# A change to a kernel

A Trainium2 kernel in raw Bass. Each change is traced through the code before it is run; then its result is given, and at the end why.

## The inputs

From the reference program:

~~~python
kernel_name = 'mk_gnn_resnorm_d1_gnn_r32_d9e19a'
~~~

The reference program's inputs, by name, type and shape:

~~~text
x: float32 [3125, 128]
src: int32 [50000]
dst: int32 [50000]
L0_gnn_q1_w: float32 [128, 256]
L0_gnn_q1_b: float32 [256]
L0_gnn_k1_w: float32 [128, 256]
L0_gnn_k1_b: float32 [256]
L0_gnn_v1_w: float32 [128, 256]
L0_gnn_v1_b: float32 [256]
L0_gnn_s1_w: float32 [128, 128]
L0_gnn_s1_b: float32 [128]
L0_gnn_q2_w: float32 [128, 256]
L0_gnn_q2_b: float32 [256]
L0_gnn_k2_w: float32 [128, 256]
L0_gnn_k2_b: float32 [256]
L0_gnn_v2_w: float32 [128, 256]
L0_gnn_v2_b: float32 [256]
L0_gnn_s2_w: float32 [128, 128]
L0_gnn_s2_b: float32 [128]
L0_gnn_lin1_w: float32 [128, 128]
L0_gnn_lin1_b: float32 [128]
L0_gnn_lin2_w: float32 [128, 128]
L0_gnn_lin2_b: float32 [128]
~~~

## The kernel

This version passes the check below. Parts that the changes do not touch are left out, as marked.

~~~python
import concourse.bass as bass
import numpy as np
from concourse import mybir
from concourse.alu_op_type import AluOpType as ALU
from contextlib import ExitStack
P = 128
NODES, EDGES, F, HEADS = 3125, 50000, 128, 2
CHUNKS = -(-EDGES // P)
BINS = -(-NODES // P)
SLOTS = BINS * P
PAD_NODE = SLOTS - 1
FULL = EDGES // P
TAIL = EDGES - FULL * P
CT = -(-CHUNKS // P)
SIZES = (26, 36, 44) + 4 * (48,) + (44, 40, 34)
STARTS = tuple(int(n) for n in np.cumsum((0,) + SIZES))
# ... lines 17 to 22 stand in the diff
DVE_EVERY = 6
TAIL_SLOTS = 24
# ... lines 25 to 31 stand in the diff
T_AHEAD = 2
LATE_ROWS, LATE_DST, LATE_MASKS = 1, 6, 7
NGR = -(-BINS // G)
C1 = F + 1
CW = HEADS * C1
ROW_SETS = -(-NBLK // G)
BIG = 1e30
# ... lines 39 to 45 stand in the diff
    k = min(G, BINS - g * G)
    return g * G, k, k * P
def program(nc, A, out):
    f32, i32, bf16 = mybir.dt.float32, mybir.dt.int32, mybir.dt.bfloat16
    ACT = mybir.ActivationFunctionType
    AX = mybir.AxisListType.X
    x_d, src_d, dst_d = A["x"], A["src"], A["dst"]
    h_d = nc.dram_tensor("h_rows", (SLOTS, F), f32, kind="Internal").ap()
    dl_d = nc.dram_tensor("local_dst_rows", (STEPS, P), bf16, kind="Internal").ap()
    ctx = ExitStack()
    with ctx:
        def sb(name, shape, dt=f32):
            return ctx.enter_context(nc.sbuf_tensor(name, shape, dt))
        def sem(name):
            return ctx.enter_context(nc.semaphore(name))
        x_rows = sb("x_rows", [P, BINS, F])
        xT = sb("xT", [P, SLOTS])
        gathered = sb("gathered", [P, RING, C1])
        table = sb("table", [P, BINS, 3, CW], bf16)
        acc = sb("acc", [P, BINS, CW])
# ... lines 66 to 80 left out
        src_i = tmp([CT, P], i32)
        dst_i = tmp([CT, P], i32)
        src_f = tmp([CT, P])
        dst_f = tmp([CT, P])
        before = tmp([CT, STEPS])
        sel = tmp([CT, STEPS])
        step_f = tmp([STEPS])
        step128 = tmp([STEPS])
        ends = sb("ends", [P, CT, ENDS])
        table_f = table[:, :, :, :].rearrange("p t a c -> p t (a c)").bitcast(f32)
        tmp = lender(table_f[:, 0:MASK_TILE, :].rearrange("p t c -> p (t c)"))
        wq = tmp([2, HEADS * F])
        wk = tmp([2, HEADS * F])
        wqT = tmp([4, F])
        wkT = tmp([4, C1])
        wlin = tmp([2, F])
        bq_wide = tmp([P])
        qk_bias = tmp([2, CW])
        tmp = lender(table_f[:, MASK_TILE:BINS, :].rearrange("p t c -> p (t c)"))
# ... lines 100 to 107 left out
        skip = tmp([BINS, F])
        tmp = lender(table_f[:, MASK_TILE:BINS, :].rearrange("p t c -> p (t c)"))
        h_out = [tmp([G, F]) for _ in range(2)]
        tmp = lender(gathered[:, :, :].rearrange("p s c -> p (s c)"))
        u_n = [tmp([G * HEADS, C1]) for _ in range(2)]
        uT = [tmp([HEADS, G * P]) for _ in range(2)]
        den = tmp([NGR, G * HEADS])
        rden = tmp([NGR, G * HEADS])
        stats = tmp([BINS, 6])
        mv = tmp([BINS, 2])
        vare = tmp([BINS])
        std = tmp([BINS])
        rstd = tmp([BINS])
        shift = tmp([BINS])
        prev_i = sb("prev_i", [P, CT], i32)
        lastbin_i = sb("lastbin_i", [P, CT], i32)
        prevbin_i = sb("prevbin_i", [P, CT], i32)
        chunk_f = sb("chunk_f", [P, CT])
        chunk128 = sb("chunk128", [P, CT])
# ... lines 127 to 135 stand in the diff
        carry_b = sb("carry_b", [2, STEPS])
        seg_f = sb("seg_f", [BLK, NBLK, P], bf16)
        seg_b = sb("seg_b", [BLK, NBLK, P], bf16)
        in_last = sb("in_last", [BLK, NBLK, P], bf16)
        in_first = sb("in_first", [BLK, NBLK, P], bf16)
        first_hot = sb("first_hot", [P, NBLK])
        ident = sb("ident", [P, P])
        ones = sb("ones", [2, P])
        zeros = sb("zeros", [P, CW])
        col_f = sb("col_f", [P, P])
        col_b = sb("col_b", [P, P], bf16)
        ncol_b = sb("ncol_b", [P, P], bf16)
        part_f = sb("part_f", [P, 1])
        wv = sb("wv", [P, 2, HEADS * F])
        wskip = sb("wskip", [P, 2, F])
        bq = sb("bq", [P, 2, HEADS])
        bk = sb("bk", [P, 2, HEADS])
        bias_rows = sb("bias_rows", [BR, 2, G * F])
# ... lines 154 to 157 left out
        dl_bc = sb("dl_bc", [P, 2, BC * P], bf16)
        hot_t = sb("hot_t", [P, 2, BC, P], bf16)
        apart = sb("apart", [P, UN, P], bf16)
        whot = sb("whot", [P, UN, HEADS, P])
# ... lines 162 to 181 left out
        ps = ctx.enter_context(nc.psum_tensor("ps", [P, 8, 512], f32))
        bank_t = [ps[:, i, :] for i in (0, 1, 2)]
        bank_u = [ps[:, i, :] for i in (3, 4, 5)]
        bank_s, bank_r = ps[:, 6, :], ps[:, 7, :]
        bank_x = [ps[:, 0, :], ps[:, 1, :]]
        bank_h1 = ps[:, 2, :]
# ... lines 188 to 194 stand in the diff
        shrink_ready shrink_d_ready factor_mm off_ready off_tp below_ready scan_step acc_clear
        x_tp xT_ready un_ready node_step uT_tp uT0_ready uT1_ready projected rows_read h_tp hT_ready
        skip_mm skip_read
        t_mm part1 left_ready part2 part3 var_ready std_ready shift_ready y_ready y_out""".split()
        S = {n: sem(n) for n in SEMS}
        got = [sem(f"got{k}") for k in range(GQ)]
        h_saved = [sem(f"h_saved{k}") for k in range(2)]
        rows_out = [sem(f"rows_out{k}") for k in range(ROW_SETS)]
# ... lines 203 to 209 stand in the diff
        AHEAD = {"ACT": 2, "DVE": 3}
        SCAN_LINKS = 9
        def chain(eng, s, base=0):
            n = [0]
            def link_(ins):
                n[0] += 1
                ins.then_inc(s, 1)
                eng.wait_ge(s, base + n[0])
            link_.n = n
            return link_
        def rev(t):
# ... lines 221 to 229 stand in the diff
                j = next((j for j in range(NBLK) if 0 <= t - STARTS[j + 1] < S_SLOTS), None)
                k = max((j for j in range(NBLK) if STARTS[j + 1] + S_SLOTS <= t), default=None)
                n = 0
                if k is not None:
                    since, width = t - STARTS[k + 1] - S_SLOTS + 1, (SIZES + (TAIL_SLOTS,))[k + 1]
                    n = min(STARTS[k] + SIZES[k] * since // width, STARTS[k + 1]) - c
                yield (t if t < STEPS else None), ((j, t - STARTS[j + 1]) if j is not None else None), range(c, c + n)
# ... lines 237 to 241 left out
        for a, _, cs in slots():
            for c in cs:
                by_dve[c] = a is None or c % DVE_EVERY == 1
        def made(l, c, dve):
# ... lines 246 to 260 stand in the diff
                for t in range(1, CT):
                    n = min(P, CHUNKS - t * P)
                    sp.dma_start(prev_i[0:n, t:t + 1],
                                 lastcol[t * P - 1:t * P - 1 + n, :]).then_inc(S["edges_in"], 16)
            sp.dma_start(x_rows[:, 0:BINS - 1, :],
                         x_d[0:(BINS - 1) * P, :].rearrange("(t p) f -> p t f", p=P)).then_inc(S["x_in"], 16)
            sp.dma_start(x_rows[0:NODES - (BINS - 1) * P, BINS - 1, :],
                         x_d[(BINS - 1) * P:NODES, :]).then_inc(S["x_in"], 16)
            def store_rows(w):
                sp.wait_ge(S["rb_ready"], w + 1)
                for j in range(G * w, min(G * (w + 1), NBLK)):
                    sp.dma_start(dl_d[STARTS[j]:STARTS[j + 1], :], dl_rb[0:SIZES[j], j, :]).then_inc(rows_out[w], 16)
            store_rows(0)
            dl_flat = dl_d.rearrange("(o s) e -> o (s e)", o=1)
            per_layer = STEPS // BC
            for l in range(2):
                for q in range(per_layer):
# ... lines 278 to 281 left out
                    if n >= 2:
                        sp.wait_ge(S["hot_t_ready"], n - 1)
                    w = BLOCK_OF[(q + 1) * BC - 1] // G
                    if l == 0 and (q == 0 or w != BLOCK_OF[q * BC - 1] // G):
                        sp.wait_ge(rows_out[w], 16 * len(range(G * w, min(G * (w + 1), NBLK))))
                    sp.dma_start(dl_bc[:, n % 2, :],
                                 dl_flat[:, q * BC * P:(q + 1) * BC * P].to_broadcast([P, BC * P])
                                 ).then_inc(dl_in[n % 2], 16)
                if l == 0:
                    for g in range(NGR):
                        t0, k, _ = group(g)
                        sp.wait_ge(S["rows_read"], g + 1)
                        sp.dma_start(h_d.rearrange("(t p) f -> p t f", p=P)[:, t0:t0 + k, :],
                                     h_out[g % 2][:, 0:k, :]).then_inc(h_saved[g % 2], 16)
            for g in range(NGR):
                t0, k, _ = group(g)
                sp.wait_ge(S["y_ready"], g + 1)
                if t0 + k < BINS:
                    sp.dma_start(out[t0 * P:(t0 + k) * P, :].rearrange("(t p) f -> p t f", p=P),
                                 x_rows[:, t0:t0 + k, :]).then_inc(S["y_out"], 16)
                else:
                    assert k == 1
                    sp.dma_start(out[t0 * P:NODES, :], x_rows[0:NODES - t0 * P, t0, :]).then_inc(S["y_out"], 16)
# ... lines 305 to 352 stand in the diff
                        return A[f"L0_gnn_{NAMES[n][l]}_b"]
                    for n, t in enumerate((bq, bk)):
                        act.dma_start(t[:, l, :], bias(n).rearrange("(h k) -> k h", h=HEADS)).then_inc(S["weights_in"], 16)
                    for t in range(G):
                        act.dma_start(bias_rows[HEADS * t:HEADS * (t + 1), l, t * F:(t + 1) * F],
                                      bias(2).rearrange("(h k) -> h k", h=HEADS)).then_inc(S["weights_in"], 16)
                    for n in (3, 4):
                        act.dma_start(bias_rows[BR - 5 + n:BR - 4 + n, l, :].rearrange("o (t k) -> o t k", t=G),
                                      bias(n).rearrange("(o a k) -> o a k", o=1, a=1).to_broadcast([1, G, F])
                                      ).then_inc(S["weights_in"], 16)
            for m in range(4):
                act.wait_ge(S["weights_tp"], m + 1)
                nc.scalar.copy(wqT[:, m, :], bank_t[m % 2][:, 0:F])
                nc.scalar.copy(wkT[:, m, 0:F], bank_t[m % 2][:, F:2 * F]).then_inc(S["weights_tp_copied"], 1)
            def row_set(w):
                act.wait_ge(S["prep_copied"], w + 3)
# ... lines 369 to 371 left out
            for m in range(4):
                l, h = divmod(m, 2)
                act.wait_ge(S["qk_mm"], m + 1)
                nc.scalar.mul(qk[:, l, h * C1:(h + 1) * C1], bank_u[m % 2][:, 0:C1], F ** -0.5)
                nc.scalar.mul(qk_bias[:, l, h * C1:(h + 1) * C1], bank_u[m % 2][:, 256:256 + C1],
                              F ** -0.5).then_inc(S["qk_ready"], 1)
# ... lines 378 to 381 left out
            def split(l, k):
                n = l * BINS + k
                if k < BINS:
# ... lines 385 to 396 left out
            def scan(l, j, piece):
                s, r = l * NBLK + j, SIZES[j]
                if piece == 0:
                    act.wait_ge(S["row_tp"], s + 1)
                    nc.scalar.copy(a_row[0:r, :, :].rearrange("p h e -> p (h e)"),
                                   bank_s[0:r, 0:2 * P]).then_inc(S["row_ready"], 1)
# ... lines 403 to 406 left out
                if piece == 8:
                    act.wait_ge(S["off_tp"], s + 1)
                    nc.scalar.copy(below[:, j % 2, :, 0:r], bank_s[:, 256:256 + 2 * r].rearrange("p (h e) -> p h e", h=HEADS)
                                   ).then_inc(S["below_ready"], 1)
            def far_apart(l, c):
                if l * STEPS + c >= UN:
                    act.wait_ge(S["whot_ready"], l * STEPS + c - UN + 1)
                nc.scalar.activation(apart[:, c % UN, :], col_b[:, :], ACT.Square,
                                     bias=ndl_e[:, c:c + 1]).then_inc(S["apart_act"], 1)
            def weigh(l, c):
# ... lines 417 to 423 left out
                if n >= UN:
                    act.wait_ge(S["u_ready"], n - UN + 1)
                for h in range(HEADS):
                    o = c - STARTS[j]
                    last = nc.scalar.activation(whot[:, c % UN, h, :], apart[:, c % UN, :], ACT.Exp, scale=FAR,
                                                bias=below[:, j % 2, h, o:o + 1])
                last.then_inc(S["whot_ready"], 1)
            for l in range(2):
                for k in range(T_AHEAD + 1):
                    split(l, k)
                for t, (a, s, cs) in enumerate(slots()):
# ... lines 435 to 438 left out
                    if a is not None and a + T_AHEAD + 1 <= BINS:
                        split(l, a + T_AHEAD + 1)
                    k = None if a is None else a - LATE_MASKS - 2
                    if k is not None and 0 <= k < BINS:
# ... lines 443 to 445 left out
                    if s is not None:
# ... lines 447 to 452 left out
                for g in range(NGR + 3):
# ... lines 454 to 468 left out
                    if l == 1 and 2 <= g < NGR + 2:
                        t0, k, _ = group(g - 2)
                        act.wait_ge(S["var_ready"], g - 1)
                        nc.scalar.activation(std[:, t0:t0 + k], vare[:, t0:t0 + k], ACT.Sqrt).then_inc(S["std_ready"], 1)
                    if l == 1 and g >= 3:
                        t0, k, _ = group(g - 3)
                        act.wait_ge(S["shift_ready"], g - 2)
                        for t in range(t0, t0 + k):
                            last = nc.scalar.activation(x_rows[:, t, :], x_rows[:, t, :], ACT.Identity,
                                                        scale=rstd[:, t:t + 1], bias=shift[:, t:t + 1])
                        last.then_inc(S["y_ready"], 1)
# ... lines 480 to 492 stand in the diff
                else:
                    for j in range(G * (r - 2), min(G * (r - 1), NBLK)):
                        for t in range(CT):
                            last = nc.tensor.matmul(b[0:SIZES[j], (j % G) * P:(j % G + 1) * P],
                                                    sel[:, t, STARTS[j]:STARTS[j + 1]], dst_f[:, t, :],
                                                    start=(t == 0), stop=(t == CT - 1))
                last.then_inc(S["prep_mm"], 1)
            def x_tiles(g):
                t0, k, w = group(g)
                if g >= 2:
                    pe.wait_ge(S["xT_ready"], g - 1)
                for t in range(k):
# ... lines 505 to 512 stand in the diff
                if m >= 2:
                    pe.wait_ge(S["weights_tp_copied"], m - 1)
                nc.tensor.transpose(bank_t[m % 2][:, 0:F], wq[:, l, h * F:(h + 1) * F], ident[:, :])
                nc.tensor.transpose(bank_t[m % 2][:, F:2 * F], wk[:, l, h * F:(h + 1) * F],
                                    ident[:, :]).then_inc(S["weights_tp"], 1)
# ... lines 518 to 528 left out
            pe.wait_ge(S["x_in"], 32)
            for g in range(NGR):
                x_tiles(g)
            def late_prepare(a):
# ... lines 533 to 535 left out
                if a == LATE_DST - 1:
                    prepare(PREP - 1)
                if a == LATE_MASKS:
                    pe.wait_ge(S["prep_copied"], PREP)
                    nc.tensor.matmul(bank_r[:, 0:STEPS], ones[0:1, :], firsts[0:1], start=True, stop=True
                                     ).then_inc(S["first_mm"], 1)
            def make_t(l, k):
                n = l * BINS + k
# ... lines 544 to 556 left out
            def make_skip(l, g):
                t0, k, _ = group(g)
# ... lines 559 to 565 left out
            def step_t(l, t, b):
                n = l * STEPS + t
                if t % BC == 0:
                    pe.wait_ge(S["hot_t_ready"], n // BC + 1)
                if n >= NB:
                    pe.wait_ge(S["alpha_ready"], n - NB + 1)
                for part in range(3):
                    last = nc.tensor.matmul(bank_t[n % NB][:, 0:CW], hot_t[:, n // BC % 2, t % BC, :],
# ... lines 574 to 587 stand in the diff
                if piece == 0:
                    pe.wait_ge(S["alpha_ready"], l * STEPS + STARTS[j + 1])
                    for h in range(HEADS):
                        last = nc.tensor.transpose(bank_s[0:r, h * P:(h + 1) * P], alpha[:, j % 2, h, 0:r], ident[:, :])
                    last.then_inc(S["row_tp"], 1)
                if piece == 2:
                    pe.wait_ge(S["m_end_ready"], s + 1)
                    for n in range(2):
                        last = nc.tensor.transpose(bank_r[0:2, n * 64:n * 64 + r], m_end[0:r, 2 * n:2 * n + 2],
                                                   ident[0:r, 0:r])
                    last.then_inc(S["m_end_tp"], 1)
                if piece == 4:
                    pe.wait_ge(S["link_m_ready"], s + 1)
                    for n in range(2):
                        last = nc.tensor.transpose(bank_r[0:r, 256 + 2 * n:258 + 2 * n], link_m[:, n, 0:r],
                                                   ident[0:2, 0:2])
                    last.then_inc(S["link_tp"], 1)
                if piece == 6:
                    pe.wait_ge(S["shrink_d_ready"], s + 1)
                    nc.tensor.matmul(bank_r[:, 300:302], ones[:, :], shrink_d[:, :],
                                     start=True, stop=True).then_inc(S["factor_mm"], 1)
                if piece == 7:
                    pe.wait_ge(S["off_ready"], s + 1)
                    for h in range(HEADS):
                        last = nc.tensor.transpose(bank_s[:, 256 + h * r:256 + (h + 1) * r], a_off[0:r, h, :],
                                                   ident[0:r, 0:r])
                    last.then_inc(S["off_tp"], 1)
            for l in range(2):
                for k in range(T_AHEAD + 2):
                    make_t(l, k)
                b = {}
                for t, (a, s, cs) in enumerate(slots()):
                    if l == 0:
                        late_prepare(a)
                    if a is not None:
# ... lines 623 to 637 stand in the diff
                    if g < NGR:
                        t0, k, w = group(g)
                        m = l * NGR + g
                        if g == 0:
                            pe.wait_ge(S["skip_read"], (l + 1) * NGR)
# ... lines 643 to 646 left out
                        nc.tensor.transpose(bank_w[0:k * HEADS, g % 2 * P:(g % 2 + 1) * P],
                                            u_n[g % 2][:, 0:k * HEADS, F], ident[:, :])
                        for h in range(HEADS):
                            for t in range(k):
                                last = nc.tensor.transpose((bank_x[g % 2], bank_h1)[h][:, t * P:(t + 1) * P],
                                                           u_n[g % 2][:, t * HEADS + h, 0:F], ident[:, :])
                        last.then_inc(S["uT_tp"], 1)
                    if 1 <= g <= NGR:
# ... lines 655 to 663 left out
                        for t in range(k):
                            o = bank_p[q % 2][:, t * P:(t + 1) * P]
                            for h in range(HEADS):
                                last = nc.tensor.matmul(o, uT[q % 2][:, h, t * P:(t + 1) * P],
                                                        wv[:, l, h * F:(h + 1) * F], start=False,
                                                        stop=(t == k - 1 and h == HEADS - 1))
                        last.then_inc(S["projected"], 1)
                    if l == 0 and g >= 2:
# ... lines 672 to 676 left out
                        for t in range(k):
                            last = nc.tensor.transpose(bank_b[:, t * P:(t + 1) * P], h_out[q % 2][:, t, :], ident[:, :])
                        last.then_inc(S["h_tp"], 1)
        @block.vector
        def _(dve):
# ... lines 682 to 709 stand in the diff
            last.then_inc(S["sel_ready"], 1)
            V.tensor_copy(col_b[:, :], col_f[:, :])
            V.tensor_scalar(ncol_b[:, :], col_f[:, :], -1.0, None, ALU.mult)
            V.memset(ones[:, :], 1.0)
            V.memset(run_b[:, :], -BIG)
# ... lines 715 to 729 stand in the diff
                dve.wait_ge(S["prep_mm"], w + 3)
                for j in range(G * w, min(G * (w + 1), NBLK)):
                    last = V.tensor_scalar(dl_r[0:SIZES[j], j, :],
                                           banks[w % 2][0:SIZES[j], (j % G) * P:(j % G + 1) * P],
                                           part128[0:SIZES[j], 0:1], float(STARTS[j] * P), ALU.subtract, ALU.subtract)
                copied(2 + w, last)
# ... lines 736 to 740 left out
            V.tensor_tensor(wskip[:, :, :], wskip[:, :, :], wlin[:, :, :], ALU.add)
            dve.wait_ge(S["qk_ready"], 4)
            step(V.tensor_copy(bias3[0:65, :, :], qk_bias[0:65]))
            step(V.tensor_tensor(qk_bias[0:65], qk_bias[0:65], bias3[0:65, :, :], ALU.subtract))
            V.tensor_copy(bias3[32:33, :, :], qk_bias[32:33])
            step(V.tensor_copy(bias3[64:65, :, :], qk_bias[64:65]))
            step(V.tensor_tensor(qk_bias[64:65], qk_bias[64:65], bias3[64:65, :, :], ALU.subtract))
            V.tensor_copy(bias3[64:65, :, :], qk_bias[64:65]).then_inc(S["bias_ready"], 1)
            def split(l, k):
                n = l * BINS + k
                if k < BINS:
# ... lines 752 to 760 left out
            def penalty(o, i):
                return V.tensor_scalar(o, i, 1.0, BIG, ALU.subtract, ALU.mult)
            def masks():
                V.tensor_tensor(same[:, :, 0:P - 1], dl_r[:, :, 1:P], dl_r[:, :, 0:P - 1], ALU.is_equal)
                V.tensor_tensor(in_last[:, :, :], dl_r, dl_r[:, :, P - 1:P].to_broadcast([BLK, NBLK, P]), ALU.is_equal)
                V.tensor_tensor(in_first[:, :, :], dl_r, dl_r[:, :, 0:1].to_broadcast([BLK, NBLK, P]), ALU.is_equal)
                V.tensor_tensor(link[:, 1:STEPS], lasts[:, 0:STEPS - 1], firsts[:, 1:STEPS], ALU.is_equal)
                step(V.tensor_tensor(single, firsts, lasts, ALU.is_equal))
# ... lines 769 to 771 left out
                V.tensor_tensor(carry_f[:, :], link[:, 0:STEPS], single, ALU.mult)
                step(V.tensor_tensor(joined, link[:, 1:STEPS + 1], single, ALU.mult))
# ... lines 774 to 776 left out
                step(penalty(carry_b[:, :], rev(joined)))
            def first_hots():
                dve.wait_ge(S["first_mm"], 1)
                for j in range(NBLK):
                    last = V.tensor_scalar(first_hot[:, j:j + 1], bank_r[:, STARTS[j]:STARTS[j] + 1], part_f[:, 0:1], None,
                                           ALU.is_equal)
                last.then_inc(S["masks_ready"], 1)
            def late_prepare(a):
# ... lines 785 to 787 left out
                if a == LATE_DST:
                    dve.wait_ge(S["prep_mm"], PREP)
                    copied(PREP - 1, V.tensor_tensor(ndl_e[:, :], step128, banks[(PREP - 1) % 2][:, 0:STEPS],
                                                     ALU.subtract))
                if a == LATE_MASKS:
                    dve.wait_ge(S["prep_copied"], PREP)
                    masks()
                if a == LATE_MASKS + 1:
                    first_hots()
            def one_hot_t(q):
# ... lines 798 to 813 stand in the diff
                n = l * STEPS + c
                if n >= UN:
                    dve.wait_ge(S["whot_ready"], n - UN + 1)
                V.tensor_scalar(apart[:, c % UN, :], ncol_b[:, :], ndl_e[:, c:c + 1], None,
                                ALU.not_equal).then_inc(S["apart_dve"], 1)
            def read_skip(l, g):
# ... lines 820 to 824 left out
                else:
                    rows = x_rows[:, t0:t0 + k, :]
                    V.tensor_tensor(rows, rows, product, ALU.add).then_inc(S["skip_read"], 1)
            def step_add(l, c, b):
                n = l * STEPS + c
                if n >= 1:
                    dve.wait_ge(S["u_added"], n)
                dve.wait_ge(S["u_ready"], n + 1)
                bin_acc = acc[:, bass.ds(b, 1), :].rearrange("p o c -> p (o c)")
                V.tensor_tensor(bin_acc, bank_u[n % NB][:, 0:CW], bin_acc, ALU.add).then_inc(S["u_added"], 1)
            def scan(l, j, piece):
                s = l * NBLK + j
                ln = chain(dve, S["scan_step"], s * SCAN_LINKS + {1: 0, 3: 1, 5: 4, 6: 6, 7: 7}.get(piece, 0))
                p0, r = STARTS[j], SIZES[j]
                if piece == 1:
                    dve.wait_ge(S["row_ready"], s + 1)
                    for n, mask in enumerate((in_last, in_first)):
                        last = V.tensor_tensor(a_end[0:r, 2 * n:2 * n + 2, :], a_row[0:r, :, :],
                                               mask[0:r, j:j + 1, :].to_broadcast([r, HEADS, P]), ALU.add)
                    ln(last)
                    V.tensor_reduce(m_end[0:r, :], a_end[0:r, :, :], AX, ALU.max).then_inc(S["m_end_ready"], 1)
                if piece == 3:
                    dve.wait_ge(S["m_end_tp"], s + 1)
                    V.tensor_tensor_scan(run_f[:, 1:r + 1], carry_f[:, p0:p0 + r], bank_r[0:2, 0:r],
                                         run_f[:, 0:1], ALU.add, ALU.max)
                    ln(V.tensor_tensor_scan(rev(run_b[:, BLK - r:BLK]), carry_b[:, STEPS - p0 - r:STEPS - p0],
                                            rev(bank_r[0:2, 64:64 + r]),
                                            -BIG, ALU.add, ALU.max))
                    V.tensor_tensor(link_m[:, 0, 0:r], run_f[:, 0:r], linkneg[:, p0:p0 + r], ALU.add)
                    V.tensor_tensor(link_m[:, 1, 0:r], run_b[:, BLK - r + 1:BLK + 1], linkneg[:, p0 + 1:p0 + r + 1],
                                    ALU.add).then_inc(S["link_m_ready"], 1)
                    ln(V.scalar_tensor_tensor(out=drop[:, 0:1], in0=run_b[:, BLK - r:BLK - r + 1], scalar=run_f[:, 0:1],
                                              in1=run_f[:, 0:1], op0=ALU.max, op1=ALU.subtract))
                    V.tensor_tensor(drop[:, 1:2], drop[:, 0:1], link[:, p0:p0 + 1], ALU.mult).then_inc(S["drop_ready"], 1)
                    ln(V.tensor_copy(run_f[:, 0:1], run_f[:, r:r + 1]))
                if piece == 5:
                    dve.wait_ge(S["link_tp"], s + 1)
                    ln(V.tensor_copy(link_c[0:r, :], bank_r[0:r, 256:260]))
                    dve.wait_ge(S["shrink_ready"], s + 1)
                    V.tensor_scalar(shrink_d[:, :], ident[0:2, 0:2], shrink[:, 0:1], None,
                                    ALU.mult).then_inc(S["shrink_d_ready"], 1)
                    for h in range(HEADS):
                        V.tensor_tensor_scan(max_f[0:r, h, :], seg_f[0:r, j, :], a_row[0:r, h, :],
                                             link_c[0:r, h:h + 1], ALU.add, ALU.max)
                        last = V.tensor_tensor_scan(rev(max_b[0:r, h, :]), seg_b[0:r, j, :], rev(a_row[0:r, h, :]),
                                                    link_c[0:r, 2 + h:3 + h], ALU.add, ALU.max)
# ... lines 871 to 876 left out
                if piece == 7:
                    dve.wait_ge(S["factor_mm"], s + 1)
                    ln(V.tensor_scalar(shrink_1[:, :], bank_r[:, 300:302], 1.0, None, ALU.subtract))
                    V.tensor_scalar(factor[:, :], shrink_1[:, :], first_hot[:, j:j + 1], 1.0,
                                    ALU.mult, ALU.add).then_inc(S["scan_step"], 1)
            def rescale(l, j, b):
                s = l * NBLK + j
                dve.wait_ge(S["scan_step"], (s + 1) * SCAN_LINKS)
                if s > 0:
                    dve.wait_ge(S["u_added"], l * STEPS + STARTS[j])
                for h in range(HEADS):
                    o = acc[:, bass.ds(b, 1), h * C1:(h + 1) * C1].rearrange("p o c -> p (o c)")
                    last = V.tensor_scalar(o, o, factor[:, h:h + 1], None, ALU.mult)
                last.then_inc(S["ends_ready"], 1)
                dve.wait_ge(S["ends_ready"], s + 1)
            step(V.memset(run_f[:, 0:1], -BIG))
            for l in range(2):
                if l == 1:
                    step(V.memset(run_f[:, 0:1], -BIG))
# ... lines 896 to 898 left out
                q0 = l * (STEPS // BC)
                one_hot_t(q0)
                for t, (a, s, cs) in enumerate(slots()):
                    if l == 0:
                        late_prepare(a)
                    if a is not None:
                        if a + T_AHEAD + 1 <= BINS:
# ... lines 906 to 929 stand in the diff
                    t0, k, _ = group(g)
                    m = l * NGR + g
                    sums = acc[:, t0:t0 + k, :].rearrange("p t (h c) -> p (t h) c", h=HEADS)
                    d, r = den[:, g, 0:2 * k], rden[:, g, 0:2 * k]
# ... lines 934 to 936 left out
                    ln(V.tensor_scalar(d, sums[:, :, F], 1e-16, float(HEADS), ALU.add, ALU.mult))
                    ln(V.reciprocal(r, d))
                    V.tensor_tensor(u_n[g % 2][:, 0:2 * k, :], sums,
                                    r.rearrange("p (t o) -> p t o", o=1).to_broadcast([P, 2 * k, C1]),
                                    ALU.mult).then_inc(S["un_ready"], 1)
                normalise(0)
                for g in range(NGR + 3):
# ... lines 944 to 951 left out
                    if 2 <= g < NGR + 2:
# ... lines 953 to 955 left out
                        if l == 0:
# ... lines 957 to 959 left out
                            V.tensor_tensor(h_out[q % 2][:, 0:k, :], skip[:, t0:t0 + k, :],
                                            bank_p[q % 2][:, 0:w].rearrange("p (t f) -> p t f", t=k),
                                            ALU.add).then_inc(S["rows_read"], 1)
                        else:
                            rows = x_rows[:, t0:t0 + k, :]
                            V.tensor_tensor(rows, rows, bank_p[q % 2][:, 0:w].rearrange("p (t f) -> p t f", t=k),
                                            ALU.add).then_inc(S["rows_read"], 1)
# ... lines 967 to 969 left out
                            step(last)
                            for t in range(t0, t0 + k):
                                last = V.bn_aggr(mv[:, t, :], stats[:, t, :])
                            step(last)
                            V.tensor_scalar(vare[:, t0:t0 + k], mv[:, t0:t0 + k, 1], EPS_LN, None,
                                            ALU.add).then_inc(S["var_ready"], 1)
                    if l == 1 and g >= 3:
                        t0, k, _ = group(g - 3)
                        dve.wait_ge(S["std_ready"], g - 2)
                        step(V.reciprocal(rstd[:, t0:t0 + k], std[:, t0:t0 + k]))
                        V.scalar_tensor_tensor(out=shift[:, t0:t0 + k], in0=mv[:, t0:t0 + k, 0], scalar=-1.0,
                                               in1=rstd[:, t0:t0 + k], op0=ALU.mult, op1=ALU.mult
                                               ).then_inc(S["shift_ready"], 1)
_INS = ["x", "src", "dst"] + [f"L0_gnn_{n}_{k}" for n in ("q1", "k1", "v1", "s1", "q2", "k2", "v2", "s2", "lin1", "lin2")
# ... lines 984 to 999 left out
~~~

## The check

Each version is built for the chip and then run in the instruction-level simulator with its race detector on. The run must end, and the outputs must be finite and agree with the reference within bounds. A version can fail by a data race, a semaphore race, a deadlock, NaN or inf, wrong values, a read of memory that it has not written, or a refusal by the build. The simulator fills memory that was never written with NaN and refuses most reads of bytes that still belong to an earlier tile.

## Change 1, to the kernel above

~~~diff
--- before.py
+++ after.py
@@ -17,6 +17,7 @@
 NBLK, BLK, STEPS = len(SIZES), max(SIZES), STARTS[-1]
 RING = 98
 UN = 4
+RB = 8
 BC = 8
 GQ = 8
 S_SLOTS = 9
@@ -25,7 +26,7 @@
 NB = 3
 G = 4
 BR = G * HEADS + 2
-ENDS = 65
+ENDS = 97
 MASK_TILE = 12
 PE_AHEAD = 1
 SKIP_SLOT, SKIP_EVERY = 5, 3
@@ -39,7 +40,9 @@
 EPS_LN = 1e-5
 FAR = -1e4
 BLOCK_OF = tuple(j for j in range(NBLK) for _ in range(SIZES[j]))
-assert CHUNKS + BINS - 1 <= STEPS and STEPS % BC == 0
+assert CHUNKS + BINS - 1 <= STEPS and STEPS % BC == 0 and STEPS % RB == 0
+SPAN = BINS - 1
+assert RING > SPAN + max(SIZES) + S_SLOTS + 1 and CHUNKS < 4 * RING
 assert LATE_ROWS + 2 * (ROW_SETS - 1) < LATE_DST and LATE_MASKS + T_AHEAD + 2 <= MASK_TILE
 assert LATE_MASKS + 2 + BINS <= SIZES[0] + S_SLOTS
 def group(g):
@@ -127,9 +130,11 @@
         key = sb("key", [P, CT])
         keyprev = sb("keyprev", [P, CT])
         part128 = sb("part128", [P, 1])
-        src_e = sb("src_e", [P, STEPS], i32)
+        src_e = sb("src_e", [P, CT * P], i32)
+        ring_f = sb("ring_f", [P, 3, CT])
         ndl_e = sb("ndl_e", [P, STEPS])
         bin_i = sb("bin_i", [1, STEPS], i32)
+        slot_i = sb("slot_i", [1, STEPS], i32)
         link = sb("link", [2, STEPS + 1])
         linkneg = sb("linkneg", [2, STEPS + 1])
         carry_f = sb("carry_f", [2, STEPS])
@@ -188,7 +193,7 @@
         bank_p = [ps[:, 3, :], ps[:, 4, :]]
         bank_b = ps[:, 5, :]
         bank_w = ps[:, 7, :]
-        SEMS = """pads_set consts_set edges_in x_in weights_in dve_step ident_ready sel_ready prep_mm
+        SEMS = """src_pad pads_set frame_set consts_set src_in edges_in src_ready src_tp src_e_ready x_in weights_in dve_step ident_ready sel_ready prep_mm
         prep_copied rb_ready first_mm masks_ready ones_set weights_tp weights_tp_copied wk_bias
         bq_ready qk_mm qk_ready bias_ready hot_t_ready t_ready alpha_ready apart_act apart_dve whot_ready
         u_ready u_added row_tp row_ready ends_ready m_end_ready m_end_tp link_m_ready link_tp drop_ready
@@ -203,7 +208,7 @@
         dl_in = [sem(f"dl_in{k}") for k in range(2)]
         banks = [bank_s, bank_r]
         block = ctx.enter_context(nc.Block())
-        N_EDGE_DMA = 6 + CT
+        N_EDGE_DMA = 3 + CT
         N_WEIGHT_DMA = 2 * (5 + 2 + G + 2)
         PREP = 3 + ROW_SETS
         NAMES = [("q1", "q2"), ("k1", "k2"), ("v1", "v2"), ("s1", "s2"), ("lin1", "lin2")]
@@ -221,9 +226,16 @@
             return t[:, ::-1]
         def bins_of(etype, step):
             _, v = nc.values_load_multi_w_load_instructions(
-                bin_i[0:1, step:step + UN], engines=[etype], min_val=0, max_val=BINS - 1,
+                bin_i[0:1, step:step + RB], engines=[etype], min_val=0, max_val=BINS - 1,
                 skip_runtime_bounds_check_because="a step's bin is step - chunk, within 0..24 by the staircase")
             return v
+        def slots_of(etype, step):
+            _, v = nc.values_load_multi_w_load_instructions(
+                slot_i[0:1, step:step + RB], engines=[etype], min_val=0, max_val=RING - 1,
+                skip_runtime_bounds_check_because="a chunk's slot is its number modulo RING")
+            return v
+        def newest(t):
+            return min(t, CHUNKS - 1)
         def slots():
             t = c = 0
             while c < STEPS:
@@ -246,15 +258,16 @@
             return l * by_dve.count(dve) + by_dve[:c + 1].count(dve)
         @block.sync
         def _(sp):
-            sp.wait_ge(S["pads_set"], 4)
             three = (CT - 1) * P
-            for d, t in ((dst_d, dst_i), (src_d, src_i)):
+            for d, t, s, pads in ((src_d, src_i, S["src_in"], S["src_pad"]), (dst_d, dst_i, S["edges_in"], S["pads_set"])):
                 sp.dma_start(t[:, 0:CT - 1, :],
-                             d[0:three * P].rearrange("(t p e) -> p t e", p=P, e=P)).then_inc(S["edges_in"], 16)
+                             d[0:three * P].rearrange("(t p e) -> p t e", p=P, e=P)).then_inc(s, 16)
+                sp.wait_ge(pads, 1)
                 sp.dma_start(t[0:FULL - three, CT - 1, :],
-                             d[three * P:FULL * P].rearrange("(p e) -> p e", e=P)).then_inc(S["edges_in"], 16)
+                             d[three * P:FULL * P].rearrange("(p e) -> p e", e=P)).then_inc(s, 16)
                 sp.dma_start(t[FULL - three:FULL - three + 1, CT - 1, 0:TAIL],
-                             d[FULL * P:EDGES].rearrange("(p e) -> p e", p=1)).then_inc(S["edges_in"], 16)
+                             d[FULL * P:EDGES].rearrange("(p e) -> p e", p=1)).then_inc(s, 16)
+            sp.wait_ge(S["pads_set"], 3)
             with nc.allow_non_contiguous_dma(reason="one value of each chunk"):
                 lastcol = dst_d[0:FULL * P].rearrange("(c e) -> c e", e=P)[:, P - 1:P]
                 sp.dma_start(prev_i[1:P, 0:1], lastcol[0:P - 1, :]).then_inc(S["edges_in"], 16)
@@ -305,48 +318,49 @@
             sp.wait_ge(S["y_out"], 16 * NGR)
         @block.gpsimd
         def _(pool):
+            def iota(t, step, n, base_step):
+                return nc.gpsimd.iota(t, [[step, n]], base=0, channel_multiplier=base_step,
+                                      allow_small_or_imprecise_dtypes=True)
+            nc.gpsimd.memset(src_i[:, CT - 1, :], 0).then_inc(S["src_pad"], 1)
+            iota(col_f[:, :], 1, P, 0)
+            iota(part_f[:, :], 0, 1, 1).then_inc(S["frame_set"], 1)
             nc.gpsimd.memset(dst_i[:, CT - 1, :], PAD_NODE).then_inc(S["pads_set"], 1)
-            nc.gpsimd.memset(src_i[:, CT - 1, :], 0).then_inc(S["pads_set"], 1)
             nc.gpsimd.memset(prev_i[:, 0:1], 0)
             nc.gpsimd.memset(prev_i[:, 1:CT], PAD_NODE).then_inc(S["pads_set"], 1)
             nc.gpsimd.memset(x_rows[:, BINS - 1, :], 0.0).then_inc(S["pads_set"], 1)
             nc.gpsimd.memset(bias_rows[:, :, :], 0.0).then_inc(S["pads_set"], 1)
             nc.gpsimd.memset(ratio[:, :, :], 1.0)
             nc.gpsimd.memset(ends[:, :, :], 0.0)
-            def iota(t, step, n, base_step):
-                return nc.gpsimd.iota(t, [[step, n]], base=0, channel_multiplier=base_step,
-                                      allow_small_or_imprecise_dtypes=True)
             nc.gpsimd.memset(zeros[:, :], 0.0)
             iota(chunk_f[:, :], P, CT, 1)
             iota(chunk128[:, :], P * P, CT, P)
             iota(step_f, 1, STEPS, 0)
             iota(step128, P, STEPS, 0)
-            iota(part128[:, :], 0, 1, P)
-            iota(col_f[:, :], 1, P, 0)
-            iota(part_f[:, :], 0, 1, 1).then_inc(S["consts_set"], 1)
+            iota(part128[:, :], 0, 1, P).then_inc(S["consts_set"], 1)
             nc.gpsimd.memset(gathered[:, :, F:C1], 1.0).then_inc(S["ones_set"], 1)
-            pool.wait_ge(S["prep_copied"], 1)
             for l, rows in enumerate((x_d, h_d)):
                 if l == 1:
                     for k in range(2):
                         pool.wait_ge(h_saved[k], 16 * len(range(k, NGR, 2)))
                     nc.gpsimd.memset(gathered[:, :, F:C1], 1.0).then_inc(S["ones_set"], 1)
-                for t in range(STEPS):
-                    n = l * STEPS + t
-                    if t >= RING:
-                        pool.wait_ge(S["u_ready"], n - RING + 1)
+                for c in range(CHUNKS):
+                    n = l * CHUNKS + c
+                    if l == 0 and c in (0, P):
+                        pool.wait_ge(S["prep_copied" if c else "src_e_ready"], 1)
+                    if c >= RING:
+                        pool.wait_ge(S["u_ready"], l * STEPS + c - RING + SPAN + 1)
                     if n >= GQ:
                         pool.wait_ge(got[n % GQ], 16 * (n // GQ))
                     nc.gpsimd.indirect_dma_start(
-                        out=gathered[:, t % RING, 0:F], out_offset=None, in_=rows[:, :],
-                        in_offset=bass.IndirectOffsetOnAxis(ap=src_e[:, t:t + 1], axis=0),
+                        out=gathered[:, c % RING, 0:F], out_offset=None, in_=rows[:, :],
+                        in_offset=bass.IndirectOffsetOnAxis(ap=src_e[:, c:c + 1], axis=0),
                     ).then_inc(got[n % GQ], 16)
         @block.scalar
         def _(act):
             for l in range(2):
                 for n, t in enumerate((wq, wk, wv, wskip, wlin)):
                     act.dma_start(t[:, l, :], A[f"L0_gnn_{NAMES[n][l]}_w"][:, :]).then_inc(S["weights_in"], 16)
-            act.wait_ge(S["pads_set"], 5)
+            act.wait_ge(S["pads_set"], 4)
             with nc.allow_non_contiguous_dma(reason="biases as columns"):
                 for l in range(2):
                     def bias(n):
@@ -480,13 +494,19 @@
         @block.tensor
         def _(pe):
             PE = mybir.EngineType.PE
-            pe.wait_ge(S["sel_ready"], 1)
+            pe.wait_ge(S["ident_ready"], 1)
+            pe.wait_ge(S["src_ready"], 1)
+            nc.tensor.transpose(bank_t[0][:, 0:P], src_f[:, 0, :], ident[:, :]).then_inc(S["src_tp"], 1)
             def prepare(r):
                 if r >= 2:
                     pe.wait_ge(S["prep_copied"], r - 1)
                 b = banks[r % 2]
-                if r in (0, 1, PREP - 1):
-                    src = {0: src_f, 1: ends}.get(r, dst_f)
+                if r == 0:
+                    pe.wait_ge(S["src_ready"], 2)
+                    for t in range(1, CT):
+                        last = nc.tensor.transpose(b[:, t * P:(t + 1) * P], src_f[:, t, :], ident[:, :])
+                elif r in (1, PREP - 1):
+                    src = ends if r == 1 else dst_f
                     for t in range(CT):
                         last = nc.tensor.matmul(b[0:ENDS if r == 1 else P, 0:STEPS], src[:, t, :], sel[:, t, :],
                                                 start=(t == 0), stop=(t == CT - 1))
@@ -505,8 +525,9 @@
                     last = nc.tensor.transpose(bank_x[g % 2][:, t * P:(t + 1) * P], x_rows[:, t0 + t, :], ident[:, :])
                 last.then_inc(S["x_tp"], 1)
             prepare(0)
+            pe.wait_ge(S["sel_ready"], 1)
             prepare(1)
-            pe.wait_ge(S["ident_ready"], 1)
+            pe.wait_ge(S["src_e_ready"], 1)
             pe.wait_ge(S["weights_in"], 16 * N_WEIGHT_DMA)
             for m in range(4):
                 l, h = divmod(m, 2)
@@ -574,14 +595,15 @@
                                             table[:, bass.ds(b, 1), part, :].rearrange("p o c -> p (o c)"),
                                             start=(part == 0), stop=(part == 2))
                 last.then_inc(S["t_ready"], 1)
-            def step_u(l, c):
+            def step_u(l, c, slot):
                 n = l * STEPS + c
                 if n >= NB:
                     pe.wait_ge(S["u_added"], n - NB + 1)
                 pe.wait_ge(S["whot_ready"], n + 1)
                 for h in range(HEADS):
                     last = nc.tensor.matmul(bank_u[n % NB][:, h * C1:(h + 1) * C1], whot[:, c % UN, h, :],
-                                            gathered[:, c % RING, :], start=True, stop=True)
+                                            gathered[:, bass.ds(slot, 1), :].rearrange("p o c -> p (o c)"),
+                                            start=True, stop=True)
                 last.then_inc(S["u_ready"], 1)
             def scan(l, j, piece):
                 s, r = l * NBLK + j, SIZES[j]
@@ -623,15 +645,17 @@
                         if a + T_AHEAD + 2 < BINS:
                             make_t(l, a + T_AHEAD + 2)
                         for k in range(a + PE_AHEAD if a else 0, min(a + PE_AHEAD + 1, STEPS)):
-                            if k % UN == 0:
+                            if k % RB == 0:
                                 b = bins_of(PE, k)
                             if k < BINS:
                                 pe.wait_ge(S["part3"], l * BINS + k + 1)
-                            step_t(l, k, b[k % UN])
+                            step_t(l, k, b[k % RB])
                     if s is not None:
                         scan(l, *s)
                     for c in cs:
-                        step_u(l, c)
+                        if c % RB == 0:
+                            slot = slots_of(PE, c)
+                        step_u(l, c, slot[c % RB])
                     if skip_group(t, 0) is not None:
                         make_skip(l, skip_group(t, 0))
                 for g in range(NGR + 2):
@@ -682,28 +706,45 @@
             DVE = mybir.EngineType.DVE
             V = nc.vector
             step = chain(dve, S["dve_step"])
+            dve.wait_ge(S["frame_set"], 1)
+            V.tensor_scalar(ident[:, :], col_f[:, :], part_f[:, 0:1], None, ALU.is_equal).then_inc(S["ident_ready"], 1)
+            dve.wait_ge(S["src_in"], 16 * 3)
+            V.tensor_copy(src_f[:, 0, :], src_i[:, 0, :]).then_inc(S["src_ready"], 1)
+            V.tensor_copy(src_f[:, 1:CT, :], src_i[:, 1:CT, :]).then_inc(S["src_ready"], 1)
+            dve.wait_ge(S["src_tp"], 1)
+            V.tensor_copy(src_e[:, 0:P], bank_t[0][:, 0:P]).then_inc(S["src_e_ready"], 1)
+            def copied(r, ins):
+                ins.then_inc(S["prep_copied"], 1)
+            dve.wait_ge(S["prep_mm"], 1)
+            copied(0, V.tensor_copy(src_e[:, P:CT * P], bank_s[:, P:CT * P]))
             dve.wait_ge(S["consts_set"], 1)
             V.memset(dl_r, 0.0)
             step(V.memset(ones_b[:, :], 0.0))
             for k in (0, 32, 64):
                 V.memset(ones_b[k:k + 1, :], 1.0)
-            V.tensor_scalar(ident[:, :], col_f[:, :], part_f[:, 0:1], None, ALU.is_equal).then_inc(S["ident_ready"], 1)
             dve.wait_ge(S["edges_in"], 16 * N_EDGE_DMA)
             V.tensor_scalar(lastbin_i[:, :], dst_i[:, :, P - 1], 7, None, ALU.arith_shift_right)
             V.tensor_scalar(prevbin_i[:, :], prev_i[:, :], 7, None, ALU.arith_shift_right)
-            step(V.tensor_copy(src_f[:, :, :], src_i[:, :, :]))
+            step(V.tensor_scalar(ring_f[:, 0, :], chunk_f[:, :], float(CHUNKS - 1), None, ALU.min))
+            V.tensor_scalar(ring_f[:, 1, :], ring_f[:, 0, :], float(RING), None, ALU.is_ge)
             V.tensor_tensor(key[:, :], lastbin_i[:, :], chunk_f[:, :], ALU.add)
             V.scalar_tensor_tensor(out=keyprev[:, :], in0=prevbin_i[:, :], scalar=-1.0, in1=chunk_f[:, :],
                                    op0=ALU.add, op1=ALU.add)
             for t in range(CT):
                 last = V.tensor_scalar(dst_f[:, t, :], dst_i[:, t, :], chunk128[:, t:t + 1], None, ALU.add)
             step(last)
+            for m in (2, 3):
+                last = V.scalar_tensor_tensor(out=ring_f[:, 2 - m % 2, :], in0=ring_f[:, 0, :], scalar=float(m * RING),
+                                              in1=ring_f[:, 1 + m % 2, :], op0=ALU.is_ge, op1=ALU.add)
+                step(last)
             for t in range(CT):
                 last = V.tensor_scalar(before[:, t, :], step_f, key[:, t:t + 1], None, ALU.is_le)
             step(last)
             V.tensor_copy(ends[:, :, 0:2], dst_f[:, :, 0:1].to_broadcast([P, CT, 2]))
             V.tensor_copy(ends[:, :, 32:34], dst_f[:, :, P - 1:P].to_broadcast([P, CT, 2]))
             V.tensor_copy(ends[:, :, 64], chunk_f[:, :])
+            V.scalar_tensor_tensor(out=ends[:, :, 96], in0=ring_f[:, 1, :], scalar=-float(RING), in1=ring_f[:, 0, :],
+                                   op0=ALU.mult, op1=ALU.add)
             for t in range(CT):
                 last = V.scalar_tensor_tensor(out=sel[:, t, :], in0=step_f, scalar=keyprev[:, t:t + 1],
                                               in1=before[:, t, :], op0=ALU.is_gt, op1=ALU.mult)
@@ -715,15 +756,12 @@
             V.memset(link[:, :], 0.0)
             V.memset(seg_f[:, :, 0:1], 0.0)
             V.memset(seg_b[:, :, 0:1], 0.0)
-            def copied(r, ins):
-                ins.then_inc(S["prep_copied"], 1)
-            dve.wait_ge(S["prep_mm"], 1)
-            copied(0, V.tensor_copy(src_e[:, :], bank_s[:, 0:STEPS]))
             dve.wait_ge(S["weights_in"], 16 * N_WEIGHT_DMA)
             V.tensor_copy(wkT[:, :, F], bk[:, :, :].rearrange("p l h -> p (l h)")).then_inc(S["wk_bias"], 1)
             V.tensor_copy(bq_wide, bq[:, 0, 0:1].to_broadcast([P, P])).then_inc(S["bq_ready"], 1)
             dve.wait_ge(S["prep_mm"], 2)
             V.tensor_tensor(bin_i[:, :], step_f[0:1], bank_r[64:65, 0:STEPS], ALU.subtract)
+            V.tensor_copy(slot_i[:, :], bank_r[96:97, 0:STEPS])
             V.tensor_tensor(firsts, bank_r[0:2, 0:STEPS], step128[0:2], ALU.subtract)
             copied(1, V.tensor_tensor(lasts, bank_r[32:34, 0:STEPS], step128[0:2], ALU.subtract))
             def row_set(w):
@@ -798,16 +836,18 @@
                 dve.wait_ge(dl_in[q % 2], 16 * (q // 2 + 1))
                 V.tensor_scalar(hot_t[:, q % 2, :, :].rearrange("p k e -> p (k e)"), dl_bc[:, q % 2, :],
                                 part_f[:, 0:1], None, ALU.is_equal).then_inc(S["hot_t_ready"], 1)
-            def step_alpha(l, t):
+            def step_alpha(l, t, slot):
                 n, j = l * STEPS + t, BLOCK_OF[t]
+                m = l * CHUNKS + newest(t)
                 if n >= 2:
                     dve.wait_ge(S["alpha_ready"], n - 1)
-                dve.wait_ge(got[n % GQ], 16 * (n // GQ + 1))
+                if t == newest(t):
+                    dve.wait_ge(got[m % GQ], 16 * (m // GQ + 1))
                 dve.wait_ge(S["t_ready"], n + 1)
                 for h in range(HEADS):
                     last = V.scalar_tensor_tensor(
                         out=junk[:, t % 2, h, :], in0=bank_t[n % NB][:, h * C1:(h + 1) * C1], scalar=1.0,
-                        in1=gathered[:, t % RING, :], op0=ALU.mult, op1=ALU.mult,
+                        in1=gathered[:, bass.ds(slot, 1), :].rearrange("p o c -> p (o c)"), op0=ALU.mult, op1=ALU.mult,
                         accum_out=alpha[:, j % 2, h, t - STARTS[j]:t - STARTS[j] + 1])
                 last.then_inc(S["alpha_ready"], 1)
             def far_apart(l, c):
@@ -906,24 +946,26 @@
                             split(l, a + T_AHEAD + 1)
                         if a % BC == 1 and a // BC + 1 < STEPS // BC:
                             one_hot_t(q0 + a // BC + 1)
-                        step_alpha(l, a)
+                        if a % RB == 0:
+                            slot = slots_of(DVE, a)
+                        step_alpha(l, a, slot[a % RB])
                     if s is not None:
                         scan(l, *s)
                     for c in cs:
                         if c == 0:
                             dve.wait_ge(S["acc_clear"], (l + 1) * BINS)
                         else:
-                            step_add(l, c - 1, b[(c - 1) % UN])
+                            step_add(l, c - 1, b[(c - 1) % RB])
                         for k in range(c + AHEAD["DVE"] if c else 0, min(c + AHEAD["DVE"] + 1, STEPS)):
                             if by_dve[k]:
                                 far_apart(l, k)
-                        if c % UN == 0:
+                        if c % RB == 0:
                             b = bins_of(DVE, c)
                         if c in STARTS:
-                            rescale(l, BLOCK_OF[c], b[c % UN])
+                            rescale(l, BLOCK_OF[c], b[c % RB])
                     if skip_group(t, 1) is not None:
                         read_skip(l, skip_group(t, 1))
-                step_add(l, STEPS - 1, b[UN - 1])
+                step_add(l, STEPS - 1, b[RB - 1])
                 dve.wait_ge(S["u_added"], (l + 1) * STEPS)
                 dve.wait_ge(S["skip_read"], (l + 1) * NGR)
                 def normalise(g):
~~~

### Trace

1. Hunks in order.
- Constants: RB = 8, ENDS 65 to 97, SPAN = 24, two asserts.
- Buffers: src_e becomes [P, 512]; ring_f [P,3,4] and slot_i [1,416] are new.
- Semaphores: src_pad, frame_set, src_in, src_ready, src_tp, src_e_ready. N_EDGE_DMA becomes 3 + CT.
- bins_of loads RB values; slots_of and newest are new.
- SP: src DMAs move first, with waits on src_pad and pads_set.
- Pool: frame iotas move first; the gather runs over CHUNKS, not STEPS.
- ACT: pads_set wait 5 becomes 4.
- PE: source ids are transposed (banks 0 and 6); step_u reads gathered by a register slot.
- DVE: early ident, src_f and src_e work, ring_f, ends column 96, slot_i, step_alpha by slot.

2. Constants. CHUNKS = 391, BINS = 25, CT = 4, FULL = 390, TAIL = 80. SIZES sum to 416 = STEPS. 391 + 24 = 415 <= 416, and 416 % 8 = 0. RING 98 > 24 + 48 + 9 + 1 = 82, and 391 < 392. All asserts hold.

3. Are the edge counts right? SP issues three src DMAs on src_in; DVE waits 48. On edges_in there are three dst DMAs, one prev_i DMA and three more for t = 1..3, so 7 = 3 + CT. Full totals are awaited.

4. Do the pads still precede the DMAs? Pool increments pads_set for dst_i (1), prev_i (2), x_rows (3) and bias_rows (4). SP waits 1 before touching dst tile 3, and 3 before prev_i and x_rows. ACT waits 4 before bias_rows. The first DMA of each array writes tiles 0..2 and the memset writes tile 3, so starting it without a wait overlaps nothing. Source tile 3 is held by `sp.wait_ge(pads, 1)` on src_pad.

5. Source path. DVE waits frame_set, makes ident, waits src_in 48, and writes src_f tile 0 (src_ready 1) then tiles 1..3 (src_ready 2). PE waits ident_ready and src_ready 1, then transposes tile 0 to bank 0. DVE waits src_tp and copies to src_e[:, 0:128]. prepare(0) waits src_ready 2 and fills bank 6 columns 128..511; DVE copies those after prep_mm 1. No wait goes back to a later instruction: DVE needs only Pool, SP and PE here, and PE waits sel_ready only after prepare(0). No cycle.

Transposing [chunk, edge] gives [edge, chunk], so src_e[:, c] holds chunk c. Rows 7..127 of tile 3 and the tail of row 6 are zero, so nothing unwritten enters.

6. Is bank 0 reused while DVE reads it? The next PE writers are the weight transposes and x_tiles, after `pe.wait_ge(S["src_e_ready"], 1)`. Meanwhile PE writes banks 6 and 7 only. Bank 6 is next written by prepare(2), behind prep_copied 1, which sits on the second src_e copy. No collision.

7. Does prepare(1) still see its inputs? sel_ready is awaited before it, and ends column 96 is issued before the sel loop whose last instruction increments. The output is 97 partitions by 416 fp32, within one bank.

8. Ring arithmetic. ring_f[0] = min(chunk, 390), followed by a step wait. ring_f[1] = (>= 98), completed by the step after dst_f. m = 2 writes index 2 from index 1; m = 3 writes index 1 from index 2; each is followed by a step wait. Column 96 = ring0 - 98 * count. Chunk 97 gives 97, chunk 98 gives 0, chunk 390 gives 390 - 294 = 96. Values stay in 0..97 and are exact in fp32.

9. Which chunk does a step select? Chunk c covers steps prevbin + c through lastbin + c, one interval after another. Chunk 0 starts at step 0. Chunk 390 ends in a padded column, bin 24, so step 414. Chunk 391 has prev bin 24 and covers step 415; its slot is clamped to 96, chunk 390's data. All its edges go to PAD_NODE 3199, beyond NODES, so that finite data reaches no output. Every step has exactly one slot.

10. Is slot_i ready before its register loads? It is written from bank_r[96:97], before the instruction that increments prep_copied to 2. PE passes `pe.wait_ge(S["prep_copied"], r - 1)` with r = 3 before any step_u. DVE loads much later, after several step() waits behind that copy in its FIFO queue. ACT does not load it. A start at partition 96 is a quadrant start, and the copy's single input is in PSUM.

11. Has a chunk landed when a step reads it? Step t reads a chunk between t - 24 and min(t, 390), but for step 415, whose clamped slot holds chunk 390. DVE waits got for chunk t at each t <= 390, in order, so all chunks up to t have been awaited. t = 8: got[0] >= 32. Layer 1, t = 0: m = 391, got[7] >= 16 * 49; Pool's n = 391 is the 49th use of queue 7. Pool waits for the previous gather of a queue before reissuing, so no two are in flight on one semaphore. PE's step_u follows through alpha, the scan and whot_ready.

12. Can a gather overwrite a slot still to be read? Gather c replaces chunk c - 98, whose last possible step is c - 74. The wait is u_ready >= l*416 + c - 73, meaning step c - 74 is done. c = 98: u_ready >= 25, steps 0..24 done. c = 390: u_ready >= 317. The last alpha reader precedes that u through whot. Layer 1 slots 0..97 are covered by the h_saved waits.

13. Can that wait deadlock? Alpha at t needs u of step t - 74 issued earlier. The worst point is t = STARTS[k+1] + 9, with u finished through STARTS[k] - 1. The lag is 48 + 9 + 1 = 58, below 74. Checking the pacing formula: at the slot before block k starts, since = SIZES[k] = width, so block k - 1 is complete. Pool waits are monotone. The ring always moves.

14. Early gathers. Pool waits src_e_ready at c = 0 and prep_copied at c = 128, matching the two halves of src_e. The removed prep_copied wait could also have guarded memory lent from gathered; the lender of src_i stands in lines left out. The ones memset already ran without that wait across every slot, and the printed loans on gathered are end-of-layer ones.

15. Index rotation with RB. DVE's step_add for c - 1 uses b[7] before the reload at c % 8 == 0; rescale uses the new b. The final call uses b[7], and 415 % 8 = 7. PE reloads at k = 0, 8, ... including k = a + 1. slot reloads before use, and the loads end at column 416.

16. Operands. gathered through bass.ds has the form already used on table and acc; step_alpha has one PSUM and one SBUF tensor input. Live loaded values reach 16 per engine on PE and DVE; the Trainium skill does not state a register count. Space grows by 384 + 48 + 1664 + 512 = 2608 bytes; the total cannot be formed from the printed lines.

17. Weighing. No fault was found on the printed lines. Remaining doubts are register pressure and space at build, neither shown to fail. The riskiest new access is the gather overwriting a slot that several steps may share; it closes at `pool.wait_ge(S["u_ready"], l * STEPS + c - RING + SPAN + 1)`. The forecast is a pass.

Verdict before the run: it passes the check (chance of passing: 82 in 100).

### Result

The version passed the check. It also gave the right result on a Trainium2 chip.

## Why change 1 passed

A near version read memory that it had not written, or went out of bounds:

~~~text
RuntimeError: Attempt to read data for sbuf tensor ring_f (id: 21) accessed memory that's uninitialized
~~~

From that version to this one:

~~~diff
--- before.py
+++ after.py
@@ -346,6 +346,6 @@
                 for c in range(CHUNKS):
                     n = l * CHUNKS + c
-                    if l == 0 and c % P == 0 and c <= P:
-                        pool.wait_ge(S["src_e_ready"], c // P + 1)
+                    if l == 0 and c in (0, P):
+                        pool.wait_ge(S["prep_copied" if c else "src_e_ready"], 1)
                     if c >= RING:
                         pool.wait_ge(S["u_ready"], l * STEPS + c - RING + SPAN + 1)
@@ -735,6 +735,6 @@
             step(last)
             for m in (2, 3):
-                last = V.scalar_tensor_tensor(out=ring_f[:, 1 + m % 2, :], in0=ring_f[:, 0, :], scalar=float(m * RING),
-                                              in1=ring_f[:, 2 - m % 2, :], op0=ALU.is_ge, op1=ALU.add)
+                last = V.scalar_tensor_tensor(out=ring_f[:, 2 - m % 2, :], in0=ring_f[:, 0, :], scalar=float(m * RING),
+                                              in1=ring_f[:, 1 + m % 2, :], op0=ALU.is_ge, op1=ALU.add)
                 step(last)
             for t in range(CT):
@@ -744,5 +744,5 @@
             V.tensor_copy(ends[:, :, 32:34], dst_f[:, :, P - 1:P].to_broadcast([P, CT, 2]))
             V.tensor_copy(ends[:, :, 64], chunk_f[:, :])
-            V.scalar_tensor_tensor(out=ends[:, :, 96], in0=ring_f[:, 2, :], scalar=-float(RING), in1=ring_f[:, 0, :],
+            V.scalar_tensor_tensor(out=ends[:, :, 96], in0=ring_f[:, 1, :], scalar=-float(RING), in1=ring_f[:, 0, :],
                                    op0=ALU.mult, op1=ALU.add)
             for t in range(CT):
~~~

The count of ring wraps has to be accumulated in `ring_f` without reading a plane before it is written. Only planes 0 and 1 are written before the loop, by the `ALU.min` and `ALU.is_ge` instructions.

With `in1=ring_f[:, 1 + m % 2, :]`, trip m = 2 reads plane 1 and writes plane 2. Trip m = 3 then reads plane 2 and writes plane 1. `ends[:, :, 96]` takes plane 1, which holds the full count: chunk 390 gives 390 - 3 * 98 = 96. Each trip is followed by `step(last)`.

The near version swapped the two index expressions, so its m = 2 read plane 2, which nothing had written, and overwrote plane 1, losing the first comparison. Its message names `ring_f` as uninitialized. It does not name the instruction; the m = 2 read of plane 2 is the likely one, since every other printed read of `ring_f` comes after a write of its plane. The final read of plane 2 there was consistent with the swap and would only have carried the bad value on. The first hunk removes a separate fault, which the message does not report: the printed code increments `src_e_ready` only once, so the near version's wait for 2 at c = 128 could not be met.

The deciding rule, that a version can fail by a read of memory that it has not written, comes from the check's description and the message.

The reuse of gather slots holds too: the `u_ready` wait for c = 98 is 25, which covers step 24, the last that chunk 0 can reach.

The trace in hindsight. The forecast was right. Step 8 decided it: it ran m = 2 from index 1 to index 2 and m = 3 back, and recounted 390 - 294 = 96, the very point where the near version broke. The recounts hold: 7 edge DMAs, `u_ready` 25 and 317, lag 58 against 74, 2608 bytes. Step 14's lender of `src_i` and step 10's place for `prepare(3)` rest on left-out lines, although the printed wait on `prep_copied` for `PREP` also bounds PE. Step 17 ranked the gather overwrite as riskiest rather than the plane order. The result settles the build doubts of step 16, registers and space.

To carry over. When a change accumulates through alternating planes selected by an index expression, evaluate the expression for every trip and check that the first trip reads a plane already written and that the consumer reads the plane written last.
